# A change to a kernel

A Trainium2 kernel in raw Bass for eight cores. Each change is traced through the code before it is run; then its result is given, and at the end why.

## The inputs

From the reference program:

~~~python
kernel_name = 'mk_prb_d1_jaxref_1024_d9d627'
~~~

The reference program's inputs, by name, type and shape, before any split over the cores:

~~~text
L0_attn_x: float32 [16, 2048, 1024]
L0_attn_Wqkv: float32 [1024, 3072]
L0_attn_bqkv: float32 [3072]
L0_attn_Wproj: float32 [1024, 1024]
L0_attn_bproj: float32 [1024]
L0_attn_mapping: int32 [4096]
L0_ffn_w_gate: float32 [2816, 1024]
L0_ffn_w_up: float32 [2816, 1024]
L0_ffn_w_down: float32 [1024, 2816]
~~~

## The kernel

This version passes the check below. Parts that the changes do not touch are left out, as marked.

~~~python
import numpy as np
import ml_dtypes
import concourse.bass as bass
import concourse.mybir as mybir
from concourse.bass_utils import run_bass_kernel_spmd
from concourse.bass_core_rust import IndirectOffsetOnAxis
from contextlib import ExitStack
F32 = mybir.dt.float32
BF16 = mybir.dt.bfloat16
F16 = mybir.dt.float16
I32 = mybir.dt.int32
U16 = mybir.dt.uint16
U32 = mybir.dt.uint32
I16 = mybir.dt.int16
AF = mybir.ActivationFunctionType
ALU = mybir.AluOpType
AX = mybir.AxisListType
SEQ = 2048
D = 1024
NT = SEQ // 128
NSEQ = 2
H = 16
I3 = 3072
FI = 2816
NKC = D // 128
NIC = FI // 128
SCALE = 0.125
VW = 16 * 65
HU = FI // 2
HB = HU // 128
NB = HU // 16
ROUND1 = 1.5 * 2.0 ** 23
SMALL = 2.0 ** 14
QSCALE = 4.0 * (1.0 - 2.0 ** -22) * SMALL
BITS = 1.5 * 2.0 ** 32
RSQRT_SEED = float(0x5F375A86)
class Sem:
    def __init__(self, handle):
        self.h = handle
        self.v = 0
    def inc(self, inst, n=1):
        inst.then_inc(self.h, n)
        self.v += n
        return self.v
def build_nc():
    nc = bass.Bass("TRN2", target_bir_lowering=False)
    xin = nc.dram_tensor("xin", [NSEQ * SEQ, D], F32, kind="ExternalInput").ap()
    Wqkv = nc.dram_tensor("Wqkv", [D, I3], F32, kind="ExternalInput").ap()
    bqkv = nc.dram_tensor("bqkv", [1, I3], F32, kind="ExternalInput").ap()
    Wproj = nc.dram_tensor("Wproj", [D, D], F32, kind="ExternalInput").ap()
    bproj = nc.dram_tensor("bproj", [1, D], F32, kind="ExternalInput").ap()
    map_cols = nc.dram_tensor("map_cols", [128, 68], I32, kind="ExternalInput").ap()
    row_no = nc.dram_tensor("row_no", [128, 2], F32, kind="ExternalInput").ap()
    wg = nc.dram_tensor("wg", [FI, D], F32, kind="ExternalInput").ap()
    wu = nc.dram_tensor("wu", [FI, D], F32, kind="ExternalInput").ap()
    wd = nc.dram_tensor("wd", [D, FI], F32, kind="ExternalInput").ap()
    ones_in = nc.dram_tensor("ones_in", [1, 128], BF16, kind="ExternalInput").ap()
    ident_in = nc.dram_tensor("ident_in", [128, 128], BF16, kind="ExternalInput").ap()
    bqk_cols = nc.dram_tensor("bqk_cols", [128, 16], F32, kind="ExternalInput").ap()
    out = nc.dram_tensor("out", [NSEQ * SEQ, D], F32, kind="ExternalOutput").ap()
    k_dram = [nc.dram_tensor(f"k_dram{q}", [8 * 128, 512], BF16, kind="Internal").ap() for q in range(NSEQ)]
    v_dram = [nc.dram_tensor(f"v_dram{q}", [9 * 64, VW], BF16, kind="Internal").ap() for q in range(NSEQ)]
    partial_dram = nc.dram_tensor("partial_dram", [NSEQ * SEQ, D], F32, kind="Internal").ap()
    wd_dram = nc.dram_tensor("wd_dram", [D, FI], BF16, kind="Internal").ap()
    with ExitStack() as st:
        sb = lambda n, s, d: st.enter_context(nc.sbuf_tensor(n, s, d))
        mksem = lambda n: Sem(st.enter_context(nc.semaphore(n)))
        NJ = NSEQ * NT
        LNX = 3
# ... lines 70 to 75 left out
        wgqT = sb("wgqT", [128, NKC, FI], BF16)
        wuqT = sb("wuqT", [128, NKC, FI], BF16)
        early = wuqT[:].rearrange("p k n -> p (k n)")
        Wkv = early[:, 0:NKC * 2 * D].rearrange("p (k n) -> p k n", n=2 * D)
        kxT = early[:, 16384:20480].rearrange("p (k t) -> p k t", t=512)
        kst1 = early[:, 20480:22528].rearrange("p (s a k) -> p s a k", a=4, k=64)
        normed = wgqT[:].rearrange("p k n -> p (k n)")
        kst0 = normed[:, 8192:12288].rearrange("p (s a k) -> p s a k", a=8, k=64)
        vst0 = normed[:, 12288:12288 + 4 * VW].rearrange("p (g h c) -> p g h c", g=4, c=65)
        lnk = [normed[:, 2048 * i:2048 * (i + 1)].bitcast(F32) for i in range(4)]
        wdqT = sb("wdqT", [128, NIC, D], BF16)
        KEARLY = 14
        xq01 = sb("xq01", [128, 2 * D], BF16)
        xqT = [xq01[:, D * i:D * (i + 1)].rearrange("p (k t) -> p k t", t=128) for i in range(2)]
        row_r = sb("row_r", [128, 8], F32)
        row_n = sb("row_n", [128, 8], F32)
        blocks = lambda ap: ap.rearrange("p (g s) -> p g s", s=16)
        spread = lambda ap, nb: ap.rearrange("p g -> p g ()").broadcast_to((128, nb, 16))
        col = lambda ap: ap.rearrange("p t -> p t ()")
        st_op = mksem("st_op")
# ... lines 96 to 122 left out
        with ExitStack() as g1:
            g1sb = lambda n, s, d: g1.enter_context(nc.sbuf_tensor(n, s, d))
            g1ps = lambda n, s, d: g1.enter_context(nc.psum_tensor(n, s, d))
# ... lines 126 to 146 left out
            QT = [g1sb(f"QT{i}", [128, 8, 256], BF16) for i in range(2)]
# ... lines 148 to 150 left out
            E = [g1sb(f"E{i}", [128, 1024], BF16) for i in range(2)]
# ... lines 152 to 159 left out
            qidx = g1sb("qidx", [128, 32], I32)
# ... lines 161 to 173 left out
            for r in range(NIC):
                chunks.append((wu, wuqT[:, :, 128 * r:128 * (r + 1)], r, 0, D))
            FIRST_GATE, FIRST_UP = 3 * NKC, 3 * NKC + NIC
            FIRST_X = FIRST_UP + NIC - 5
            chunks[FIRST_X:FIRST_X] = [(xin, xqT[r][:, :, :], r, 0, D) for r in range(2)]
            NCH = len(chunks)
            PRO = 15
            TAIL = 3
            quota = [1 if J in (1, 2, 3, 4, 6, 8, 10, 12, 14, 16, 18) else 2 for J in range(NJ)]
            assert PRO + sum(quota) + TAIL == NCH + 1
            slots_of = lambda J: list(range(PRO + sum(quota[:J]), PRO + sum(quota[:J + 1]))) if J < NJ else []
            tail_slots = list(range(NCH + 1 - TAIL, NCH + 1))
            q_step = lambda J: ((J + 2 + J % 2) // 2, (J + 1) % 2)
            HCH = [(0, 6), (6, 6), (12, 4)]
            PRO_TURNS = [("t", "k", 0, j) for j in range(4)], [("t", "q", 0, j) for j in (0, 1)], [("t", "q", 0, j) for j in (2, 3)]
            turned_at = lambda J: ([("t", "q", (J + 5) // NT, (J + 5) % NT)] if 0 <= J and J + 5 < NJ else []) + \
                                  ([("t", "k", 1, J - 1)] if 1 <= J <= 4 else [])
            kv_at = lambda J: [("k", 1, J - 5)] if 5 <= J <= 8 else [("v", 1, J - 9)] if 9 <= J <= 12 else []
            order = PRO_TURNS[0] + [("k", 0, b) for b in range(4)] + PRO_TURNS[1] + [("v", 0, g) for g in range(4)] + \
                PRO_TURNS[2] + [("q", 0, 0), ("q", 0, 1), ("q", 1, 0), ("t", "q", 0, 4)]
            for J in range(NJ + 2):
                order += turned_at(J)
                if J >= 2:
                    order.append(("p", J - 2))
                if q_step(J)[0] < NJ // 2:
                    order.append(("q",) + q_step(J))
                order += kv_at(J)
                if 1 <= J <= NJ:
                    order.append(("a", J - 1))
            ring = {}
            taken = 0
            for key in order:
                ring[key] = taken
                taken += {"t": 1, "k": 2, "v": 2, "q": 2, "p": 2, "a": 1}[key[0]]
            pieces = [key for key in order if key[0] == "t"]
            kpiece = lambda q, g: pieces.index(("t", "k", q, g))
            qpiece = lambda J: pieces.index(("t", "q", J // NT, J % NT))
            NP = len(pieces)
            assert NP == 2 * 4 + NJ
            rows_of = lambda m: lnk[pieces[m][3]] if pieces[m][1] == "k" else lnx[(NT * pieces[m][2] + pieces[m][3]) % LNX]
            POSH = lambda h: 8 * (h % 2) + h // 2
            cld = mksem("cld")
            wqld, wkvld, wpld = mksem("wqld"), mksem("wkvld"), mksem("wpld")
            idx_a, idx_b, idx_c, idx_d, idx_ready = [mksem("idx_" + n) for n in ("a", "b", "c", "d", "ready")]
            zeroed, zst, ones_done = mksem("zeroed"), mksem("zst"), mksem("ones_done")
            ln_nm, ln_xn, xs_nm = mksem("ln_nm"), mksem("ln_xn"), mksem("xs_nm")
            wl = [mksem(f"wl{i}") for i in range(2)]
            wt = [mksem(f"wt{i}") for i in range(2)]
            w_am, w_sc, w_rc, w_v, w_k, w_vh, w_q, w_out = [
                mksem("w_" + n) for n in ("am", "sc", "rc", "v", "k", "vh", "q", "out")]
            gathk = [mksem(f"gathk{i}") for i in range(4)]
            gathq = [mksem(f"gathq{i}") for i in range(LNX)]
            r_full, r_free = mksem("r_full"), mksem("r_free")
            kvst = mksem("kvst")
            kvg = [mksem(f"kvg{i}") for i in range(3)]
            sc_half, pv_half = mksem("sc_half"), mksem("pv_half")
            sc_done, mx_done, nb_done, e_done, pv_done = [mksem(n) for n in
                                                         ("sc_done", "mx_done", "nb_done", "e_done", "pv_done")]
            ls_done, lr_done, at_done = mksem("ls_done"), mksem("lr_done"), mksem("at_done")
# ... lines 233 to 235 left out
            with nc.Block() as blk:
                @blk.sync
                def _(sync):
                    def w_store(c):
# ... lines 240 to 245 left out
                        if c == FIRST_GATE:
                            sync.wait_ge(ln_xn.h, kpiece(1, 3) + 1)
                            sync.wait_ge(kvst.h, 16 * 5)
                        if c == FIRST_UP:
                            sync.wait_ge(r_full.h, ring[("v", 1, 3)] + 2)
                            sync.wait_ge(kvst.h, 16 * (5 + 6))
                        if c == FIRST_X:
                            sync.wait_ge(ln_xn.h, NP)
                        sync.dma_start_transpose(out=wdst, in_=wcl[c % 2][:, 0:cw]).then_inc(wt[c % 2].h, 16)
                    def wd_early(r):
                        if r == 0:
                            sync.wait_ge(r_full.h, ring[("q", NJ // 2 - 1, 1)] + 2)
                            sync.wait_ge(wt[0].h, 16 * FIRST_GATE // 2)
                            sync.wait_ge(wt[1].h, 16 * FIRST_GATE // 2)
                        sync.dma_start_transpose(out=wdqT[:, 0:KEARLY, 128 * r:128 * (r + 1)],
                                                 in_=wd_dram[128 * r:128 * (r + 1), 0:128 * KEARLY]
                                                 ).then_inc(wdl_early.h, 16)
# ... lines 263 to 275 left out
                    for i, c in enumerate(tail_slots):
                        w_store(c - 1)
                        if i < 2:
                            wd_early(6 + i)
                    sync.wait_ge(wdl_early.h, 16 * NKC)
                    sync.wait_ge(wt[0].h, 16 * ((NCH + 1) // 2))
                    sync.wait_ge(wt[1].h, 16 * (NCH // 2))
                @blk.gpsimd
                def _(gpsimd):
                    def wkv_load(k):
                        gpsimd.dma_start(out=Wkv[:, k, :], in_=Wqkv[128 * k:128 * (k + 1), D:3 * D]).then_inc(wkvld.h, 16)
                    def gather_k(q, j):
                        if q == 1:
                            gpsimd.wait_ge(ln_xn.h, kpiece(0, j) + 1)
                        gpsimd.indirect_dma_start(lnk[j], None, xin[:, :],
                                                  IndirectOffsetOnAxis(kidx[:, 4 * q + j:4 * q + j + 1], 0)).then_inc(gathk[j].h, 16)
                    def gather_q(n):
                        if n >= LNX:
                            gpsimd.wait_ge(ln_xn.h, qpiece(n - LNX) + 1)
                        gpsimd.indirect_dma_start(lnx[n % LNX], None, xin[:, :],
                                                  IndirectOffsetOnAxis(qidx[:, n:n + 1], 0)).then_inc(gathq[n % LNX].h, 16)
                    def gather_kv(J):
                        q, j = J // NT, J % NT
                        if j == 0:
                            gpsimd.wait_ge(kvst.h, 16 * (5 + 6 * q))
                        if J >= 3:
                            gpsimd.wait_ge(pv_done.h, J - 2)
                        for b in range(2):
                            gpsimd.indirect_dma_start(Ks[J % 3][:, b, :], None, k_dram[q][:, :],
                                                      IndirectOffsetOnAxis(kblk[:, 2 * j + b:2 * j + b + 1], 0)
                                                      ).then_inc(kvg[J % 3].h, 16)
                        gpsimd.indirect_dma_start(Vs[J % 3][:, :], None, v_dram[q][:, :],
                                                  IndirectOffsetOnAxis(vblk[:, j:j + 1], 0)).then_inc(kvg[J % 3].h, 16)
                    for k in range(2):
                        wkv_load(k)
                    gpsimd.wait_ge(idx_ready.h, 6)
                    for j in range(4):
                        gather_k(0, j)
                    for k in range(2, NKC):
                        wkv_load(k)
                    gpsimd.dma_start(out=bv_bf[:], in_=bqkv[:, 2 * D:3 * D]).then_inc(wkvld.h, 16)
                    for n in range(3):
                        gather_q(n)
                    gpsimd.memset(vst[:], 0.0).then_inc(zeroed.h, 1)
                    gpsimd.wait_ge(zeroed.h, 1)
                    for q in range(NSEQ):
                        gpsimd.dma_start(out=v_dram[q][512:576, :],
                                         in_=vst[0:64].rearrange("p h c -> p (h c)")).then_inc(zst.h, 16)
                    for k in range(NKC):
                        gpsimd.dma_start(out=Wq[:, k, :], in_=Wqkv[128 * k:128 * (k + 1), 0:D]).then_inc(wqld.h, 16)
                    gpsimd.wait_ge(zst.h, 16 * NSEQ)
                    gpsimd.memset(vst[:, :, 64:65], 1.0).then_inc(ones_done.h, 1)
                    gpsimd.memset(vst0[:, :, :, 64:65], 1.0).then_inc(ones_done.h, 1)
                    for n in range(3, 5):
                        gather_q(n)
                    for k in range(NKC):
                        gpsimd.dma_start(out=Wproj_sb[:, k, :], in_=Wproj[128 * k:128 * (k + 1), :]).then_inc(wpld.h, 16)
                    gpsimd.dma_start(out=bproj_bf[:], in_=bproj[:, :]).then_inc(wpld.h, 16)
                    for j in range(4):
                        gather_k(1, j)
                    for n in range(5, 8):
                        gather_q(n)
                    gather_kv(0)
                    gather_kv(1)
                    for J in range(NJ):
                        if J + 8 < NJ:
                            gather_q(J + 8)
                        if J + 2 < NJ:
                            gather_kv(J + 2)
                @blk.tensor
                def _(tensor):
                    use = [0]
                    def bank():
                        n = use[0]
                        if n >= 3:
                            tensor.wait_ge(r_free.h, n - 2)
                        use[0] = n + 1
                        return psR[n % 3]
                    def turn(key, src):
                        assert use[0] == ring[key]
                        ps = bank()[:].bitcast(BF16)
                        mm = None
                        for k in range(NKC):
                            mm = tensor.transpose(ps[:, 128 * k:128 * (k + 1)], src[:, 128 * k:128 * (k + 1)], ident[:])
                        mm.then_inc(r_full.h, 1)
                    def turn_piece(m):
                        tensor.wait_ge(ln_xn.h, m + 1)
                        turn(pieces[m], xg[m % 2])
                    def turn_at(J):
                        tensor.wait_ge(at_done.h, J + 1)
                        turn(("a", J), at[:])
                    def k_blocks(q, b):
                        if b == 0:
                            tensor.wait_ge(r_free.h, ring[("t", "k", q, 3)] + 1)
                        assert use[0] == ring[("k", q, b)]
                        for a in (2 * b, 2 * b + 1):
                            ps = bank()
                            mm = None
                            for k in range(NKC):
                                mm = tensor.matmul(ps[:], Wkv[:, k, 128 * a:128 * (a + 1)], kxT[:, k, :],
                                                   start=(k == 0), stop=(k == NKC - 1))
                            mm.then_inc(r_full.h, 1)
                    def v_rows(q, g):
                        assert use[0] == ring[("v", q, g)]
                        for oc in range(2):
                            ps = bank()
                            for k in range(NKC):
                                tensor.matmul(ps[:], kxT[:, k, 128 * g:128 * (g + 1)],
                                              Wkv[:, k, D + 512 * oc:D + 512 * (oc + 1)], start=(k == 0), stop=False)
                            tensor.matmul(ps[:], ones_bf[0:1, :], bv_bf[0:1, 512 * oc:512 * (oc + 1)],
                                          start=False, stop=True).then_inc(r_full.h, 1)
                    def q_half(g, half):
                        src = xgT[g % 2]
                        if half == 0:
                            for j in (2 * g, 2 * g + 1):
                                tensor.wait_ge(r_free.h, ring[pieces[qpiece(j)]] + 1)
                        assert use[0] == ring[("q", g, half)]
                        for b in range(2 * half, 2 * half + 2):
                            ps = bank()
                            mm = None
                            for a in range(2):
                                for k in range(NKC):
                                    mm = tensor.matmul(ps[:, 256 * a:256 * (a + 1)],
                                                       Wq[:, k, 128 * (2 * b + a):128 * (2 * b + a + 1)],
                                                       src[:, k, :], start=(k == 0), stop=(k == NKC - 1))
                            mm.then_inc(r_full.h, 1)
                    def scores(J, par):
                        g = J // 2
                        if par == 0:
                            tensor.wait_ge(r_free.h, ring[("q", g, 1)] + 2)
                            tensor.wait_ge(kvg[J % 3].h, 48 * (J // 3 + 1))
                            if J >= 1:
                                tensor.wait_ge(e_half.h, J)
                        else:
                            tensor.wait_ge(sc_half.h, J + 1)
                            if J >= 1:
                                tensor.wait_ge(e_done.h, J)
                        p0 = 64 * par
                        mm = None
                        for a in range(8):
                            for b in range(2):
                                c0 = 128 * (J % 2) + 64 * b
                                mm = tensor.matmul(psS[64 * b:64 * b + 64, 64 * (8 * par + a):64 * (8 * par + a + 1)],
                                                   Ks[J % 3][p0:p0 + 64, b, 64 * a:64 * (a + 1)],
                                                   QT[g % 2][p0:p0 + 64, a, c0:c0 + 64], start=True, stop=True)
                        mm.then_inc((sc_half if par == 0 else sc_done).h, 1)
                    def pv(J, b):
                        if b == 0:
# ... lines 424 to 428 left out
                        p0 = 64 * b
                        mm = None
                        for h in range(H):
                            c0 = 512 * (h // 6) + 65 * (h % 6)
                            mm = tensor.matmul(psP[p0:p0 + 64, c0:c0 + 65], E[J % 2][p0:p0 + 64, 64 * POSH(h):64 * (POSH(h) + 1)],
                                               Vs[J % 3][p0:p0 + 64, 65 * h:65 * (h + 1)], start=True, stop=True)
                        mm.then_inc((pv_half if b == 0 else pv_done).h, 1)
                    def proj(J, oc):
                        if oc == 0:
                            tensor.wait_ge(r_free.h, ring[("a", J)] + 1)
                            assert use[0] == ring[("p", J)]
                        ps = bank()
                        for k in range(NKC):
                            tensor.matmul(ps[:], atT[:, k, :], Wproj_sb[:, k, 512 * oc:512 * (oc + 1)],
                                          start=(k == 0), stop=False)
                        tensor.matmul(ps[:], ones_bf[0:1, :], bproj_bf[0:1, 512 * oc:512 * (oc + 1)],
                                      start=False, stop=True).then_inc(r_full.h, 1)
                    tensor.wait_ge(cld.h, 16 * 5)
                    tensor.wait_ge(wkvld.h, 16 * (NKC + 1))
                    for j in range(4):
                        turn_piece(kpiece(0, j))
                    for b in range(4):
                        k_blocks(0, b)
                    for n in (0, 1):
                        turn_piece(qpiece(n))
                    for g in range(4):
                        v_rows(0, g)
                    for n in (2, 3):
                        turn_piece(qpiece(n))
                    tensor.wait_ge(wqld.h, 16 * NKC)
                    q_half(0, 0)
                    q_half(0, 1)
                    q_half(1, 0)
                    turn_piece(qpiece(4))
                    tensor.wait_ge(wpld.h, 16 * (NKC + 1))
                    scores(0, 0)
                    scores(0, 1)
                    for J in range(NJ + 2):
                        for key in turned_at(J):
                            turn_piece(pieces.index(key))
                        if 0 <= J - 2 < NJ:
                            proj(J - 2, 0)
                            proj(J - 2, 1)
                        if J + 1 < NJ:
                            scores(J + 1, 0)
                        if q_step(J)[0] < NJ // 2:
                            q_half(*q_step(J))
                        if J + 1 < NJ:
                            scores(J + 1, 1)
                        for kind, q, b in kv_at(J):
                            (k_blocks if kind == "k" else v_rows)(q, b)
                        if 1 <= J <= NJ:
                            turn_at(J - 1)
                        if J < NJ:
                            pv(J, 0)
                            pv(J, 1)
                @blk.scalar
                def _(scal):
                    def w_load(c):
                        wsrc, wdst, r, c0, cw = chunks[c]
                        if c >= 2:
                            scal.wait_ge(w_k.h, c - 1)
                        scal.dma_start(out=wrow[c % 2][:, 0:cw],
                                       in_=wsrc[128 * r:128 * (r + 1), c0:c0 + cw]).then_inc(wl[c % 2].h, 16)
                    def x_norm(c):
                        r = c - FIRST_X
                        scal.wait_ge(xs_nm.h, r + 1)
                        w_n.inc(scal.activation(wrow[c % 2][:], wrow[c % 2][:], AF.Identity,
                                                bias=row_n[:, r:r + 1], scale=row_r[:, r:r + 1]))
                    def w_pass(c):
                        if c >= NCH:
                            return
                        cw = chunks[c][4]
                        scal.wait_ge(w_v.h, c + 1)
                        w_k.inc(scal.activation(wki[c % 2][:, 0:cw], wrow[c % 2][:, 0:cw], AF.Copy,
                                                scale=QSCALE, bias=-0.5))
                        scal.wait_ge(w_k.h, c + 1)
                        if c >= 2:
                            scal.wait_ge(wt[c % 2].h, 16 * (c // 2))
                        w_vh.inc(scal.activation(wcl[c % 2][:, 0:cw].bitcast(F16), wki[c % 2][:, 0:cw], AF.Copy,
                                                 scale=0.25 / SMALL, bias=0.125 / SMALL))
                        if c + 2 < NCH:
                            w_load(c + 2)
                        if FIRST_X <= c + 1 < FIRST_X + 2:
                            x_norm(c + 1)
                    def ln_apply(m):
                        scal.wait_ge(ln_nm.h, m // 2 + 1)
                        if m >= 2:
                            scal.wait_ge(r_full.h, ring[pieces[m - 2]] + 1)
                        ln_xn.inc(scal.activation(xg[m % 2], rows_of(m), AF.Identity,
                                                  bias=row_n[:, m % 8:m % 8 + 1], scale=row_r[:, m % 8:m % 8 + 1]))
                    def turned(key):
                        scal.wait_ge(r_full.h, ring[key] + 1)
                        return psR[ring[key] % 3][:].bitcast(BF16).rearrange("p (k t) -> p k t", t=128)
                    def piece_evac(m):
                        key = pieces[m]
                        _, kind, q, j = key
                        if kind == "k":
                            dst = kxT[:, :, 128 * j:128 * (j + 1)]
                            if q == 1 and j == 0:
                                scal.wait_ge(r_full.h, ring[("v", 0, 3)] + 2)
                        else:
                            g = (NT * q + j) // 2
                            dst = xgT[g % 2][:, :, 128 * (j % 2):128 * (j % 2 + 1)]
                            if g >= 2:
                                scal.wait_ge(r_full.h, ring[("q", g - 2, 1)] + 2)
                        scal.copy(dst, turned(key)).then_inc(r_free.h, 1)
                    def at_evac(J):
                        if J >= 1:
                            scal.wait_ge(r_full.h, ring[("p", J - 1)] + 2)
                        scal.copy(atT[:], turned(("a", J))).then_inc(r_free.h, 1)
                    def k_evac(q, b):
# ... lines 541 to 543 left out
                        for i in range(2):
                            a = 2 * b + i
                            dst = kst0[:, :, a, :] if q == 0 else kst1[:, :, a % 4, :]
                            scal.wait_ge(r_full.h, n + i + 1)
                            scal.activation(dst, psR[(n + i) % 3][:].rearrange("p (s k) -> p s k", k=64),
                                            AF.Identity, bias=bqk[:, 8 + a:9 + a]).then_inc(r_free.h, 1)
# ... lines 550 to 558 left out
                    def v_evac(q, g):
# ... lines 560 to 565 left out
                        for oc in range(2):
                            scal.wait_ge(r_full.h, n + oc + 1)
                            scal.copy(dst[:, 8 * oc:8 * (oc + 1), 0:64],
                                      psR[(n + oc) % 3][:].rearrange("p (h d) -> p h d", d=64)).then_inc(r_free.h, 1)
                        scal.wait_ge(r_free.h, n + 2)
                        scal.dma_start(out=v_dram[q][128 * g:128 * (g + 1), :],
                                       in_=dst.rearrange("p h c -> p (h c)")).then_inc(kvst.h, 16)
                    def q_evac(g, half):
                        n = ring[("q", g, half)]
                        if half == 0 and g >= 2:
                            scal.wait_ge(sc_done.h, 2 * (g - 1))
                        for i in range(2):
                            b = 2 * half + i
                            scal.wait_ge(r_full.h, n + i + 1)
                            for a in range(2 * b, 2 * b + 2):
                                ev = scal.activation(QT[g % 2][:, a, :], psR[(n + i) % 3][:, 256 * (a % 2):256 * (a % 2 + 1)],
                                                     AF.Identity, bias=bqk[:, a:a + 1])
                            ev.then_inc(r_free.h, 1)
                    def exps(J):
                        scal.wait_ge(nb_done.h, J + 1)
                        if J >= 2:
                            scal.wait_ge(pv_done.h, J - 1)
                        for half, full in ((0, e_half), (1, e_done)):
                            for h in range(8 * half, 8 * half + 8):
                                ev = scal.activation(E[J % 2][:, 64 * h:64 * (h + 1)], psS[:, 64 * h:64 * (h + 1)],
                                                     AF.Exp, scale=SCALE, bias=nb_s[J % 2][:, h:h + 1])
                            ev.then_inc(full.h, 1)
                    def proj_evac(J):
                        n = ring[("p", J)]
                        if J >= 1:
                            scal.wait_ge(pst.h, 16 * J)
                        for oc in range(2):
                            scal.wait_ge(r_full.h, n + oc + 1)
                            scal.copy(po[:, 512 * oc:512 * (oc + 1)], psR[(n + oc) % 3][:]).then_inc(r_free.h, 1)
                        scal.wait_ge(r_free.h, n + 2)
                        scal.dma_start(out=partial_dram[128 * J:128 * (J + 1), :], in_=po[:]).then_inc(pst.h, 16)
# ... lines 602 to 626 left out
                    v_evac(0, 1)
                    w_pass(7)
                    v_evac(0, 2)
                    v_evac(0, 3)
                    w_pass(8)
                    piece_evac(qpiece(2))
                    piece_evac(qpiece(3))
                    ln_apply(qpiece(4))
                    ln_apply(qpiece(5))
                    w_pass(9)
                    q_evac(0, 0)
                    w_pass(10)
                    q_evac(0, 1)
                    w_pass(11)
                    q_evac(1, 0)
                    piece_evac(qpiece(4))
                    for c in range(12, PRO):
                        w_pass(c)
                    for J in range(NJ + 2):
                        slots = slots_of(J)
                        if J < NJ:
                            exps(J)
                        for key in turned_at(J):
                            piece_evac(pieces.index(key))
                        for c in slots[0:1]:
                            w_pass(c)
                        if 0 <= J - 2 < NJ - 1:
                            proj_evac(J - 2)
                        for key in turned_at(J + 1):
                            ln_apply(pieces.index(key))
                        if q_step(J)[0] < NJ // 2:
                            q_evac(*q_step(J))
                        for kind, q, b in kv_at(J):
                            (k_evac if kind == "k" else v_evac)(q, b)
                        if 1 <= J <= NJ:
                            at_evac(J - 1)
                        for c in slots[1:]:
                            w_pass(c)
                        if J == NJ:
                            w_pass(tail_slots[0])
                            proj_evac(NJ - 1)
                            for c in tail_slots[1:]:
# ... lines 669 to 671 left out
                def _(vec):
                    def slot(c):
                        pre, post = c < NCH, 1 <= c <= NCH
                        b = c - 1
                        if pre:
                            cw = chunks[c][4]
                            nb = cw // 16
                            v = wrow[c % 2][:, 0:cw]
                            am, rs, sc = wam[c % 2][:, 0:nb], wrs[c % 2][:, 0:nb], wsc[c % 2][:, 0:nb]
                        if post:
                            pw = chunks[b][4]
                            pb = pw // 16
                            w = wcl[b % 2][:, 0:pw]
                        if pre:
                            if FIRST_X <= c < FIRST_X + 2:
                                x_stats(c)
                                vec.wait_ge(w_n.h, c - FIRST_X + 1)
                            else:
                                vec.wait_ge(wl[c % 2].h, 16 * (c // 2 + 1))
                            w_am.inc(vec.tensor_reduce(am, blocks(v), AX.X, ALU.max, apply_absolute_value=True))
                        if post:
                            vec.wait_ge(w_vh.h, b + 1)
                            w_q.inc(vec.tensor_scalar(w.bitcast(U16), w.bitcast(U16), BITS, BITS, ALU.add, ALU.subtract))
                        if pre:
                            vec.wait_ge(w_am.h, c + 1)
                            w_sc.inc(vec.tensor_scalar(sc, am, SMALL / 6.0, SMALL * 1e-12, ALU.mult, ALU.max))
                        if pre:
                            vec.wait_ge(w_sc.h, c + 1)
                            w_rc.inc(vec.reciprocal(rs, sc))
                        if pre:
                            vec.wait_ge(w_rc.h, c + 1)
                            w_v.inc(vec.tensor_tensor(blocks(v), blocks(v), spread(rs, nb), ALU.mult))
                        if post:
                            vec.wait_ge(w_q.h, b + 1)
                            w_out.inc(vec.tensor_tensor(blocks(w), blocks(w.bitcast(F16)), spread(wsc[b % 2][:, 0:pb], pb), ALU.mult))
                    def ln_batch(i):
                        for m in (2 * i, 2 * i + 1):
                            _, kind, q, j = pieces[m]
                            if kind == "k":
                                vec.wait_ge(gathk[j].h, 16 * (q + 1))
                            else:
                                vec.wait_ge(gathq[(NT * q + j) % LNX].h, 16 * ((NT * q + j) // LNX + 1))
                        if i >= 4:
                            vec.wait_ge(ln_xn.h, 2 * (i - 3))
                        c0 = 2 * i % 8
                        ln_nm.inc(row_stats(vec, [rows_of(2 * i), rows_of(2 * i + 1)], 2,
                                            row_r[:, c0:c0 + 2], row_n[:, c0:c0 + 2]))
                    def x_stats(c):
                        r = c - FIRST_X
                        vec.wait_ge(wl[c % 2].h, 16 * (c // 2 + 1))
                        vec.wait_ge(ln_xn.h, NP)
                        xs_nm.inc(row_stats(vec, [wrow[c % 2][:]], 3, row_r[:, r:r + 1], row_n[:, r:r + 1]))
                    batches_at = lambda J: [m // 2 for m in map(pieces.index, turned_at(J)) if m % 2 == 0]
                    def colmax(J):
                        vec.wait_ge(sc_done.h, J + 1)
                        mx_done.inc(vec.tensor_reduce(mx_s[J % 2][:], psS[:].rearrange("p (h q) -> p h q", q=64),
                                                      AX.X, ALU.max))
                        vec.wait_ge(mx_done.h, J + 1)
                        if J >= 2:
                            vec.wait_ge(e_done.h, J - 1)
                        nb_done.inc(vec.tensor_single_scalar(nb_s[J % 2][:], mx_s[J % 2][:], -SCALE, ALU.mult))
                    def norm(J):
                        vec.wait_ge(pv_done.h, J + 1)
                        for c, (h0, nh) in enumerate(HCH):
                            ls_done.inc(vec.tensor_scalar_add(
                                ls[:, h0:h0 + nh].rearrange("p h -> p h ()"),
                                psP[:, 512 * c:512 * c + 65 * nh].rearrange("p (h c) -> p h c", c=65)[:, :, 64:65],
                                1e-6))
                        vec.wait_ge(ls_done.h, 3 * (J + 1))
                        lr_done.inc(vec.reciprocal(lr[:], ls[:]))
                        vec.wait_ge(lr_done.h, J + 1)
                        if J >= 1:
                            vec.wait_ge(r_full.h, ring[("a", J - 1)] + 1)
                        for c, (h0, nh) in enumerate(HCH):
                            mul = vec.scalar_tensor_tensor(
                                at[:, 64 * h0:64 * (h0 + nh)].rearrange("p (h d) -> p h d", d=64),
                                psP[:, 512 * c:512 * c + 65 * nh].rearrange("p (h c) -> p h c", c=65)[:, :, 0:64],
                                ucol[:, J % NT:J % NT + 1],
                                lr[:, h0:h0 + nh].rearrange("p h -> p h ()").broadcast_to((128, nh, 64)),
                                ALU.mult, ALU.mult)
                        mul.then_inc(at_done.h, 1)
# ... lines 753 to 788 left out
                    slot(5)
                    ln_batch(3)
                    slot(6)
                    slot(7)
                    ln_batch(4)
                    for c in range(8, PRO):
                        slot(c)
                    for i in batches_at(1):
                        ln_batch(i)
                    for J in range(NJ + 1):
                        slots = slots_of(J)
                        if J < NJ:
                            colmax(J)
                        for c in slots[0:1]:
                            slot(c)
                        if J >= 1:
                            norm(J - 1)
                        for c in slots[1:]:
                            slot(c)
                        for i in batches_at(J + 2):
                            ln_batch(i)
                    for c in tail_slots:
                        slot(c)
        with ExitStack() as g2:
            g2sb = lambda n, s, d: g2.enter_context(nc.sbuf_tensor(n, s, d))
            g2ps = lambda n, s, d: g2.enter_context(nc.psum_tensor(n, s, d))
# ... lines 815 to 833 left out
            NTT = NSEQ * NT
            NU = 2 * NTT
            UCH = [(0, 512), (512, 512), (1024, 384)]
# ... lines 837 to 851 left out
            with nc.Block() as blk:
# ... lines 853 to 892 left out
                @blk.gpsimd
                def _(gpsimd):
                    for r in range(NTT):
                        gpsimd.wait_ge(pld[r % 2].h, 16 * (r // 2 + 1))
                        gpsimd.dma_start(out=pp[r % 2][:], in_=xin[128 * r:128 * (r + 1), :],
                                         accum_op=ALU.add).then_inc(pacc[r % 2].h, 16)
                @blk.tensor
                def _(tensor):
                    for s in range(NU + 3):
# ... lines 902 to 923 left out
                        if u >= 0:
                            r, half = u // 2, u % 2
                            if u == 0:
                                tensor.wait_ge(wdl.h, 16 * NKC)
                            tensor.wait_ge(hqt[u % 3].h, 16 * (u // 3 + 1))
                            if half == 0 and r >= 1:
# ... lines 930 to 1075 left out
~~~

## The check

Each version is built for the chip and then run in the instruction-level simulator with its race detector on. The run must end, and the outputs must be finite and agree with the reference within bounds. A version can fail by a data race, a semaphore race, a deadlock, NaN or inf, wrong values, a read of memory that it has not written, or a refusal by the build. The simulator fills memory that was never written with NaN and refuses most reads of bytes that still belong to an earlier tile.

## Change 1, to the kernel above

~~~diff
--- before.py
+++ after.py
@@ -82,6 +82,7 @@
         normed = wgqT[:].rearrange("p k n -> p (k n)")
         kst0 = normed[:, 8192:12288].rearrange("p (s a k) -> p s a k", a=8, k=64)
         vst0 = normed[:, 12288:12288 + 4 * VW].rearrange("p (g h c) -> p g h c", g=4, c=65)
+        lny = [normed[:, 16448 + 2048 * i:16448 + 2048 * (i + 1)].bitcast(F32) for i in range(2)]
         lnk = [normed[:, 2048 * i:2048 * (i + 1)].bitcast(F32) for i in range(4)]
         wdqT = sb("wdqT", [128, NIC, D], BF16)
         KEARLY = 14
@@ -177,9 +178,9 @@
             FIRST_X = FIRST_UP + NIC - 5
             chunks[FIRST_X:FIRST_X] = [(xin, xqT[r][:, :, :], r, 0, D) for r in range(2)]
             NCH = len(chunks)
-            PRO = 15
+            PRO = 11
             TAIL = 3
-            quota = [1 if J in (1, 2, 3, 4, 6, 8, 10, 12, 14, 16, 18) else 2 for J in range(NJ)]
+            quota = [1 if J in (1, 2, 3, 4, 6, 8, 10) else 2 for J in range(NJ)]
             assert PRO + sum(quota) + TAIL == NCH + 1
             slots_of = lambda J: list(range(PRO + sum(quota[:J]), PRO + sum(quota[:J + 1]))) if J < NJ else []
             tail_slots = list(range(NCH + 1 - TAIL, NCH + 1))
@@ -192,12 +193,11 @@
             order = PRO_TURNS[0] + [("k", 0, b) for b in range(4)] + PRO_TURNS[1] + [("v", 0, g) for g in range(4)] + \
                 PRO_TURNS[2] + [("q", 0, 0), ("q", 0, 1), ("q", 1, 0), ("t", "q", 0, 4)]
             for J in range(NJ + 2):
-                order += turned_at(J)
                 if J >= 2:
                     order.append(("p", J - 2))
                 if q_step(J)[0] < NJ // 2:
                     order.append(("q",) + q_step(J))
-                order += kv_at(J)
+                order += turned_at(J) + kv_at(J)
                 if 1 <= J <= NJ:
                     order.append(("a", J - 1))
             ring = {}
@@ -210,7 +210,11 @@
             qpiece = lambda J: pieces.index(("t", "q", J // NT, J % NT))
             NP = len(pieces)
             assert NP == 2 * 4 + NJ
-            rows_of = lambda m: lnk[pieces[m][3]] if pieces[m][1] == "k" else lnx[(NT * pieces[m][2] + pieces[m][3]) % LNX]
+            q_buf = lambda n: lny[n - 3] if n in (3, 4) else lnx[n % 3 if n < 3 else (n - 5) % 3]
+            q_sem = lambda n: (gathy[n - 3], 16) if n in (3, 4) else \
+                (gathq[n], 16) if n < 3 else (gathq[(n - 5) % 3], 16 * ((n - 5) // 3 + 2))
+            q_prev = lambda n: n - 3 if n >= 8 else n - 5
+            rows_of = lambda m: lnk[pieces[m][3]] if pieces[m][1] == "k" else q_buf(NT * pieces[m][2] + pieces[m][3])
             POSH = lambda h: 8 * (h % 2) + h // 2
             cld = mksem("cld")
             wqld, wkvld, wpld = mksem("wqld"), mksem("wkvld"), mksem("wpld")
@@ -223,6 +227,7 @@
                 mksem("w_" + n) for n in ("am", "sc", "rc", "v", "k", "vh", "q", "out")]
             gathk = [mksem(f"gathk{i}") for i in range(4)]
             gathq = [mksem(f"gathq{i}") for i in range(LNX)]
+            gathy = [mksem(f"gathy{i}") for i in range(2)]
             r_full, r_free = mksem("r_full"), mksem("r_free")
             kvst = mksem("kvst")
             kvg = [mksem(f"kvg{i}") for i in range(3)]
@@ -290,10 +295,10 @@
                         gpsimd.indirect_dma_start(lnk[j], None, xin[:, :],
                                                   IndirectOffsetOnAxis(kidx[:, 4 * q + j:4 * q + j + 1], 0)).then_inc(gathk[j].h, 16)
                     def gather_q(n):
-                        if n >= LNX:
-                            gpsimd.wait_ge(ln_xn.h, qpiece(n - LNX) + 1)
-                        gpsimd.indirect_dma_start(lnx[n % LNX], None, xin[:, :],
-                                                  IndirectOffsetOnAxis(qidx[:, n:n + 1], 0)).then_inc(gathq[n % LNX].h, 16)
+                        if n >= 5:
+                            gpsimd.wait_ge(ln_xn.h, qpiece(q_prev(n)) + 1)
+                        gpsimd.indirect_dma_start(q_buf(n), None, xin[:, :],
+                                                  IndirectOffsetOnAxis(qidx[:, n:n + 1], 0)).then_inc(q_sem(n)[0].h, 16)
                     def gather_kv(J):
                         q, j = J // NT, J % NT
                         if j == 0:
@@ -314,7 +319,7 @@
                     for k in range(2, NKC):
                         wkv_load(k)
                     gpsimd.dma_start(out=bv_bf[:], in_=bqkv[:, 2 * D:3 * D]).then_inc(wkvld.h, 16)
-                    for n in range(3):
+                    for n in range(5):
                         gather_q(n)
                     gpsimd.memset(vst[:], 0.0).then_inc(zeroed.h, 1)
                     gpsimd.wait_ge(zeroed.h, 1)
@@ -326,17 +331,17 @@
                     gpsimd.wait_ge(zst.h, 16 * NSEQ)
                     gpsimd.memset(vst[:, :, 64:65], 1.0).then_inc(ones_done.h, 1)
                     gpsimd.memset(vst0[:, :, :, 64:65], 1.0).then_inc(ones_done.h, 1)
-                    for n in range(3, 5):
+                    for n in range(5, 8):
                         gather_q(n)
+                    for j in range(2):
+                        gather_k(1, j)
+                    gather_kv(0)
+                    gather_kv(1)
                     for k in range(NKC):
                         gpsimd.dma_start(out=Wproj_sb[:, k, :], in_=Wproj[128 * k:128 * (k + 1), :]).then_inc(wpld.h, 16)
                     gpsimd.dma_start(out=bproj_bf[:], in_=bproj[:, :]).then_inc(wpld.h, 16)
-                    for j in range(4):
+                    for j in range(2, 4):
                         gather_k(1, j)
-                    for n in range(5, 8):
-                        gather_q(n)
-                    gather_kv(0)
-                    gather_kv(1)
                     for J in range(NJ):
                         if J + 8 < NJ:
                             gather_q(J + 8)
@@ -384,21 +389,21 @@
                                               Wkv[:, k, D + 512 * oc:D + 512 * (oc + 1)], start=(k == 0), stop=False)
                             tensor.matmul(ps[:], ones_bf[0:1, :], bv_bf[0:1, 512 * oc:512 * (oc + 1)],
                                           start=False, stop=True).then_inc(r_full.h, 1)
-                    def q_half(g, half):
+                    def q_bank(g, half, i):
                         src = xgT[g % 2]
-                        if half == 0:
+                        if half == 0 and i == 0:
                             for j in (2 * g, 2 * g + 1):
                                 tensor.wait_ge(r_free.h, ring[pieces[qpiece(j)]] + 1)
-                        assert use[0] == ring[("q", g, half)]
-                        for b in range(2 * half, 2 * half + 2):
-                            ps = bank()
-                            mm = None
-                            for a in range(2):
-                                for k in range(NKC):
-                                    mm = tensor.matmul(ps[:, 256 * a:256 * (a + 1)],
-                                                       Wq[:, k, 128 * (2 * b + a):128 * (2 * b + a + 1)],
-                                                       src[:, k, :], start=(k == 0), stop=(k == NKC - 1))
-                            mm.then_inc(r_full.h, 1)
+                        assert use[0] == ring[("q", g, half)] + i
+                        b = 2 * half + i
+                        ps = bank()
+                        mm = None
+                        for a in range(2):
+                            for k in range(NKC):
+                                mm = tensor.matmul(ps[:, 256 * a:256 * (a + 1)],
+                                                   Wq[:, k, 128 * (2 * b + a):128 * (2 * b + a + 1)],
+                                                   src[:, k, :], start=(k == 0), stop=(k == NKC - 1))
+                        mm.then_inc(r_full.h, 1)
                     def scores(J, par):
                         g = J // 2
                         if par == 0:
@@ -434,6 +439,8 @@
                                                Vs[J % 3][p0:p0 + 64, 65 * h:65 * (h + 1)], start=True, stop=True)
                         mm.then_inc((pv_half if b == 0 else pv_done).h, 1)
                     def proj(J, oc):
+                        if J == 0 and oc == 0:
+                            tensor.wait_ge(wpld.h, 16 * (NKC + 1))
                         if oc == 0:
                             tensor.wait_ge(r_free.h, ring[("a", J)] + 1)
                             assert use[0] == ring[("p", J)]
@@ -456,25 +463,26 @@
                     for n in (2, 3):
                         turn_piece(qpiece(n))
                     tensor.wait_ge(wqld.h, 16 * NKC)
-                    q_half(0, 0)
-                    q_half(0, 1)
-                    q_half(1, 0)
+                    for g, half in ((0, 0), (0, 1), (1, 0)):
+                        q_bank(g, half, 0)
+                        q_bank(g, half, 1)
                     turn_piece(qpiece(4))
-                    tensor.wait_ge(wpld.h, 16 * (NKC + 1))
                     scores(0, 0)
                     scores(0, 1)
                     for J in range(NJ + 2):
-                        for key in turned_at(J):
-                            turn_piece(pieces.index(key))
                         if 0 <= J - 2 < NJ:
                             proj(J - 2, 0)
                             proj(J - 2, 1)
                         if J + 1 < NJ:
                             scores(J + 1, 0)
                         if q_step(J)[0] < NJ // 2:
-                            q_half(*q_step(J))
+                            q_bank(*q_step(J), 0)
                         if J + 1 < NJ:
                             scores(J + 1, 1)
+                        if q_step(J)[0] < NJ // 2:
+                            q_bank(*q_step(J), 1)
+                        for key in turned_at(J):
+                            turn_piece(pieces.index(key))
                         for kind, q, b in kv_at(J):
                             (k_blocks if kind == "k" else v_rows)(q, b)
                         if 1 <= J <= NJ:
@@ -633,21 +641,16 @@
                     piece_evac(qpiece(3))
                     ln_apply(qpiece(4))
                     ln_apply(qpiece(5))
+                    q_evac(0, 0)
                     w_pass(9)
-                    q_evac(0, 0)
+                    q_evac(0, 1)
                     w_pass(10)
-                    q_evac(0, 1)
-                    w_pass(11)
                     q_evac(1, 0)
                     piece_evac(qpiece(4))
-                    for c in range(12, PRO):
-                        w_pass(c)
                     for J in range(NJ + 2):
                         slots = slots_of(J)
                         if J < NJ:
                             exps(J)
-                        for key in turned_at(J):
-                            piece_evac(pieces.index(key))
                         for c in slots[0:1]:
                             w_pass(c)
                         if 0 <= J - 2 < NJ - 1:
@@ -656,6 +659,8 @@
                             ln_apply(pieces.index(key))
                         if q_step(J)[0] < NJ // 2:
                             q_evac(*q_step(J))
+                        for key in turned_at(J):
+                            piece_evac(pieces.index(key))
                         for kind, q, b in kv_at(J):
                             (k_evac if kind == "k" else v_evac)(q, b)
                         if 1 <= J <= NJ:
@@ -710,7 +715,7 @@
                             if kind == "k":
                                 vec.wait_ge(gathk[j].h, 16 * (q + 1))
                             else:
-                                vec.wait_ge(gathq[(NT * q + j) % LNX].h, 16 * ((NT * q + j) // LNX + 1))
+                                vec.wait_ge(q_sem(NT * q + j)[0].h, q_sem(NT * q + j)[1])
                         if i >= 4:
                             vec.wait_ge(ln_xn.h, 2 * (i - 3))
                         c0 = 2 * i % 8
~~~

### Trace

1. The diff, hunk by hunk.
- `lny`: two fp32 row buffers inside `normed` (wgqT), from bf16 offset 16448.
- `PRO` 15→11 and a new `quota`.
- `order`: `turned_at(J)` moves from the front of trip J to after `p` and `q`.
- `q_buf`, `q_sem`, `q_prev`, `rows_of`: pieces 3 and 4 go to `lny`, the others to `lnx`; new semaphores `gathy`.
- gpsimd: five early `gather_q`, then 5 to 7; `gather_k(1,0..1)` and `gather_kv(0..1)` go ahead of the Wproj loads.
- tensor: `q_half` is split into `q_bank`; the `wpld` wait moves into `proj(0,0)`; turns move after the second `q_bank`.
- scalar: `piece_evac` moves after `q_evac`; prologue passes 11 to 14 go.
- vector: `ln_batch` waits through `q_sem`.

2. Bounds of `lny`. `vst0` covers 12288 to 12288+4·1040 = 16448, and `lny` covers 16448 to 20544, inside 8·2816 = 22528. `kst0` ends at 12288 and `lnk` at 8192, so none of the printed aliases of wgqT overlaps. Does a gate transpose overwrite it too soon? `if c == FIRST_GATE` waits for `ln_xn >= kpiece(1, 3) + 1`. The pieces are k0 0–3, q0,q1 4–5, q2,q3 6–7, q4 8, q5 9, then q6,k(1,0) 10–11; q7,k(1,1) 12–13; 14–15; 16–17. So the wait is for 18, which covers the reads of pieces 7 and 8.

3. Counts. NJ = 32 and NCH = 24+22+22+2 = 70. The new quota sums to 7+25·2 = 57, and 11+57+3 = 71 = NCH+1, as the assert asks. Slots still run 0 to 70.

4. Buffer reuse on the q gathers. n = 0,1,2 use lnx 0,1,2 at count 16; n = 5,6,7 reuse them at 32 with `q_prev` 0,1,2; n = 8 uses lnx 0 at 16·(1+2) = 48 with predecessor 5; n = 31 uses lnx 2 at 16·(8+2) = 160 with predecessor 28. Each reissue follows `ln_xn` for its predecessor, and that apply in turn follows the wait on the predecessor's gather. No two gathers in flight share a semaphore.

5. The gpsimd order. Could `gather_kv(0)` block something it needs? It waits for `kvst >= 80`, the five q=0 stores; the printed work they need has been issued before it: Wkv, bv, the early gathers, `ones_done`. The Wproj load is now behind that wait, but its reader waits: `if J == 0 and oc == 0: tensor.wait_ge(wpld.h, ...)`. `gather_k(1,2)` waits for `ln_xn >= 3`, a prologue value. No cycle there. The bodies of `v_evac` and `k_evac` are partly left out, so their remaining waits are not judged.

6. Ring numbering in the prologue. t 0–3, k 4–11, t 12–13, v 14–21, t 22–23, q 24–29, t(q4) 30. Trip 0: `q_step(0)` = (1,1), slots 31 and 32; `turned_at(0)` = q5, slot 33. Trip 1: `q_step(1)` = (2,0), slots 34 and 35; `turned_at(1)` = q6 and k(1,0), slots 36 and 37; `a` 0 at 38. The tensor program issues in this order, so its asserts hold. The scalar evacuations come in the same order, so `r_free` still names slots correctly.

7. Scalar order against the three banks. Trip J on scalar: `exps(J)`, one `w_pass`, `proj_evac(J-2)`, `ln_apply` for `turned_at(J+1)`, `q_evac(*q_step(J))`, then the moved `piece_evac` for `turned_at(J)`. Each `ln_apply(m)` waits for `r_full >= ring[pieces[m - 2]] + 1`. Can the turn it waits for run before `q_evac`?

8. Trip 0. `turned_at(1)` gives m = 10 and 11. m = 10 waits for piece 8, slot 30, already turned. m = 11 waits for piece 9, slot 33, so `r_full >= 34`. On tensor, slot 31 needs `r_free >= 29`, slot 32 needs 30 and slot 33 needs 31. `piece_evac(qpiece(4))` released slot 30, so `r_free` is 31. `scores(1,0)` needs `e_half >= 1` and `scores(1,1)` needs `e_done >= 1`, both raised by `exps(0)` just before. Slot 33 fills without `q_evac`; this trip goes through with no bank to spare. Afterwards `q_evac(1,1)` and `piece_evac(9)` bring `r_free` to 34.

9. Trip 1. `turned_at(2)` gives m = 12 and 13. `exps(1)` lets `scores(2,0)` and `scores(2,1)` go; tensor fills slots 34 and 35 (`bank()` needs `r_free` 32 and 33, the piece waits ahead of slot 34 need 34) and turns piece 10 in slot 36 (needing 34, which holds). `ln_apply(12)` waits for piece 10: `r_full >= 37`, satisfied. `ln_apply(13)` waits for piece 11 in slot 37: `r_full >= 38`.

10. Slot 37 on tensor: `bank()` has n = 37 and executes `tensor.wait_ge(r_free.h, n - 2)`, that is 35. The 35th increment is the release of slot 34, the first bank of `q_evac(2,0)`. That call is behind `ln_apply(13)` on the scalar engine. Does any other instruction increment `r_free`? Among the printed increments all are scalar evacuations, and those between here and `q_evac` are none: `proj_evac` is skipped as J-2 < 0. The engines' own streams are in order, so scalar cannot pass its wait. Tensor waits for scalar's slot 34, scalar waits for tensor's slot 37: a cycle.

11. Did the earlier order avoid it? With turns at the head of the trip, their slots preceded the q slots and `piece_evac` ran before `ln_apply`, so no q bank stood in front. The moved turns created the dependency. It has no timing in it: 34 is the greatest value that `r_free` can reach while scalar stands at `ln_apply(13)`.

12. Remaining places. `q_bank` keeps the piece waits at its first bank and each bank keeps its own `start`/`stop` groups. The vector tail keeps the slots in order. `w_pass(c)` for c = 11 on moves into the loop, matching the vector's `range(8, PRO)`. No earlier certain fault turned up.

13. Forecast: tensor and scalar should stop against each other in trip J = 1, tensor at `r_free >= 35` and scalar at `r_full >= 38`. No schedule avoids it, so it comes ahead of any possible race behind these two waits.

Verdict before the run: it deadlocks (chance of passing: 3 in 100).

### Result

The version deadlocked.

~~~text
DeadlockException: Deadlock detected!
simulate(): machine quiescent with 5 timeline(s) still parked — deadlock:
  Core 0: PE waits for ACT, ACT waits for PE.
  Core 0: PE is stuck at I-1165 (EventSemaphore, just before kernel.py:364): r_free (Sem138) is 34 and must be >= 35. ACT I-5969 (Activation, kernel.py:589) would add 1, but comes 5 instructions after I-5964, where ACT is stuck; 197 more instructions would add to it.
  Core 0: ACT is stuck at I-5964 (EventSemaphore, just before kernel.py:526): r_full (Sem137) is 37 and must be >= 38. PE I-1173 (Matmult, kernel.py:364) would add 1, but comes 8 instructions after I-1165, where PE is stuck; 194 more instructions would add to it.
  Core 0: SP is stuck at I-79 (EventSemaphore, just before kernel.py:248): w_out (Sem127) is 14 and must be >= 15. DVE I-8140 (TensorTensor, kernel.py:711) would add 1, but comes 58 instructions after I-8082, where DVE is stuck; 55 more instructions would add to it.
  Core 0: DVE is stuck at I-8082 (EventSemaphore, just before kernel.py:741): pv_done (Sem149) is 1 and must be >= 2. PE I-1218 (Matmult, kernel.py:438) would add 1, but comes 53 instructions after I-1165, where PE is stuck; 30 more instructions would add to it.
  Core 0: PL is stuck at I-320 (EventSemaphore, just before kernel.py:309): pv_done (Sem149) is 1 and must be >= 2. PE I-1218 (Matmult, kernel.py:438) would add 1, but comes 53 instructions after I-1165, where PE is stuck; 30 more instructions would add to it.
~~~

## Trying a fix

Steps 9 and 10 found this fault: PE at I-1165 has `r_free` 34 and needs 35; ACT at I-5964 has `r_full` 37 and needs 38. The repair can let `q_evac` raise `r_free` before `ln_apply` waits, keeping the moved turns; reordering ACT alone suffices.

~~~diff
--- before.py
+++ after.py
@@ -656,8 +656,8 @@
                         if 0 <= J - 2 < NJ - 1:
                             proj_evac(J - 2)
+                        if q_step(J)[0] < NJ // 2:
+                            q_evac(*q_step(J))
                         for key in turned_at(J + 1):
                             ln_apply(pieces.index(key))
-                        if q_step(J)[0] < NJ // 2:
-                            q_evac(*q_step(J))
                         for key in turned_at(J):
                             piece_evac(pieces.index(key))
~~~

In trip 1 `q_evac(2, 0)` releases slots 34 and 35, so slot 37 can fill before `ln_apply(13)` asks for it. Trips 2 and 3 follow the same pattern, and later applies wait for a turn of their own trip or an earlier one. The turns of trip J use rows applied in trip J-1, so the delay closes no new cycle. The remaining risk is a race among the new buffers or in left-out lines that the deadlock hid. Chance of passing: 87 in 100.

The patched version passed the check.

The run confirms that moving `ln_apply` behind `q_evac` on ACT ends the deadlock and that no further fault showed in the simulator; the patched version was not run on a chip. The patch cures the fault and keeps the moved turns. It gives up the chance for ACT to apply the next rows while it would otherwise wait for the q banks. The printed code shows no other place to mend.

## Why change 1 failed

The deciding rule comes from the code: three banks are released in order, and each engine runs its waits in its own stream. Before the change the turns held earlier slots than the q banks, and `piece_evac` ran ahead of `ln_apply`, so no release that the awaited turn needed stood behind the wait. A chip would hang too, though that was not run: the Trainium skill's page "Debugging Trainium Hangs" lists unsatisfiable semaphore waits as a cause.

The trace in hindsight. Steps 8 to 11 decided it, and they hold. Step 1 misnames the users of its buffers: the "pieces 3 and 4" that go to `lny` are q rows 3 and 4, which are pieces 7 and 8 as step 2 has them; only the other q rows go to `lnx`, while the k pieces stay in `lnk`. The result settles the question opened in step 7, whether the awaited turn can run before `q_evac`: in trip 1 it cannot. Step 5 left the partly omitted bodies of `v_evac` and `k_evac` unjudged, and the verdict did not rest on them. The trace named no second fault, and the patched version showed none in the check.

To carry over. When work is moved within a ring of shared banks, renumber the slots for the first trips and check, for every wait on a filled slot, that the releases needed to fill it do not come later in the waiting engine's own stream, and do not depend through another engine on something that does.
